# A change to a kernel

A Trainium2 kernel in raw Bass for eight cores. Each change is traced through the code before it is run; then its result is given, and at the end why.

## The inputs

From the reference program:

~~~python
kernel_name = 'mk_seq_postln_d1_jaxref_1024_1a40e1'
def setup_inputs(seed: int = 0):
    np.random.seed(seed)
    _w = jnp.asarray
    def _L0_attn_setup():
        import jax, jax.numpy as jnp
        import numpy as np
        import math
        B, N, E, D = (4, 8192, 1024, 64)
        key = jax.random.key(seed)
        kx, kq, kk, kv, ko = jax.random.split(key, 5)
        x = jax.random.normal(kx, (B, N, E), dtype=jnp.float32)
        wq = jnp.sign(jax.random.normal(kq, (D, E), dtype=jnp.float32)) / math.sqrt(E)
        wk = jnp.sign(jax.random.normal(kk, (D, E), dtype=jnp.float32)) / math.sqrt(E)
        wv = jnp.sign(jax.random.normal(kv, (D, E), dtype=jnp.float32)) / math.sqrt(E)
        wo = jnp.sign(jax.random.normal(ko, (E, D), dtype=jnp.float32)) / math.sqrt(D)
        return {'x': x, 'wq': wq, 'wk': wk, 'wv': wv, 'wo': wo}
    _L0_attn_in = _L0_attn_setup()
    def _L0_ffn_setup():
        import jax, jax.numpy as jnp
        import numpy as np
        D_IN, D_HID = (1024, 4096)
        def _ternary(key, shape):
            return jax.random.randint(key, shape, -1, 2).astype(jnp.float32)
        def _tlin(x, w, s):
            return jnp.einsum('bsi,oi->bso', x, w) * s
        key = jax.random.key(seed)
        ks = jax.random.split(key, 12)
        inv = lambda fan: 1.0 / np.sqrt(fan).astype(np.float32)
        return {'x': jax.random.normal(ks[0], (4, 2048, D_IN), dtype=jnp.float32), 'w1_w': _ternary(ks[1], (D_HID, D_IN)), 'w1_s': jax.random.uniform(ks[2], (D_HID,), dtype=jnp.float32) * inv(D_IN), 'w2_w': _ternary(ks[3], (D_HID, D_IN)), 'w2_s': jax.random.uniform(ks[4], (D_HID,), dtype=jnp.float32) * inv(D_IN), 'h1_w': _ternary(ks[5], (D_HID, D_HID)), 'h1_s': jax.random.uniform(ks[6], (D_HID,), dtype=jnp.float32) * inv(D_HID), 'h2_w': _ternary(ks[7], (D_HID, D_HID)), 'h2_s': jax.random.uniform(ks[8], (D_HID,), dtype=jnp.float32) * inv(D_HID), 'w3_w': _ternary(ks[9], (D_IN, D_HID)), 'w3_s': jax.random.uniform(ks[10], (D_IN,), dtype=jnp.float32) * inv(D_HID)}
    _L0_ffn_in = _L0_ffn_setup()
    _d = {
        "L0_attn_x": _L0_attn_in["x"],
        "L0_attn_wq": _L0_attn_in["wq"],
        "L0_attn_wk": _L0_attn_in["wk"],
        "L0_attn_wv": _L0_attn_in["wv"],
        "L0_attn_wo": _L0_attn_in["wo"],
        "L0_ffn_w1_w": _L0_ffn_in["w1_w"],
        "L0_ffn_w1_s": _L0_ffn_in["w1_s"],
        "L0_ffn_w2_w": _L0_ffn_in["w2_w"],
        "L0_ffn_w2_s": _L0_ffn_in["w2_s"],
        "L0_ffn_h1_w": _L0_ffn_in["h1_w"],
        "L0_ffn_h1_s": _L0_ffn_in["h1_s"],
        "L0_ffn_h2_w": _L0_ffn_in["h2_w"],
        "L0_ffn_h2_s": _L0_ffn_in["h2_s"],
        "L0_ffn_w3_w": _L0_ffn_in["w3_w"],
        "L0_ffn_w3_s": _L0_ffn_in["w3_s"],
    }
    _x0 = _d["L0_attn_x"]
    _d["L0_attn_x"] = jax.random.normal(jax.random.fold_in(jax.random.key(seed), 1), (1, 16384, 1024), dtype=_x0.dtype)
    del _x0
    return _d
~~~

## The kernel

This version passes the check below. Parts that the changes do not touch are left out, as marked.

~~~python
import math
import numpy as np
import concourse.bass as bass
import concourse.mybir as mybir
from concourse.bass_utils import run_bass_kernel_spmd
from contextlib import ExitStack
F32 = mybir.dt.float32
BF16 = mybir.dt.bfloat16
AF = mybir.ActivationFunctionType
ALU = mybir.AluOpType
NTOK = 16384
E = 1024
EC = E // 128
D = 64
H = 4096
HC = H // 128
OWN = 2048
NG = NTOK // 512
HALF = 1024
CH = 2048
NS = 2
# ... lines 22 to 28 stand in the diff
W3BEGIN = (3, 1, 2, 0)
# ... lines 30 to 42 stand in the diff
    def din(name, shape):
        return nc.dram_tensor(name, shape, F32, kind="ExternalInput").ap()
# ... lines 45 to 48 left out
    w12 = din("w12", [32, 128, CH])
    h1 = din("h1", [64, 128, CH])
    h2 = din("h2", [64, 128, CH])
    w3 = din("w3", [16, 128, CH])
    scv = din("scv", [128, 128])
    s3v = din("s3v", [128, E])
# ... lines 55 to 60 stand in the diff
        return EE(nc.sbuf_tensor(name, shape, dt))
    def sem(name):
        return EE(nc.semaphore(name))
    def sems(name, n):
        return [sem(f"{name}{i}") for i in range(n)]
    R0 = sb("R0", [128, 4 * 8192], BF16)
    R1 = sb("R1", [128, 2 * 8192], BF16)
    S = sb("S", [128, 40960], BF16)
    WST = sb("WST", [128, NS * CH], F32)
    WR = sb("WR", [128, 3 * UNIT], BF16)
    T3 = sb("T3", [128, 1536], F32)
    SC = sb("SC", [128, 128], F32)
# ... lines 73 to 80 left out
    RS = sb("RS", [128, 32], F32)
    NMR = sb("NMR", [128, 32], F32)
    P = [EE(nc.psum_tensor(f"P{i}", [128, 1024], F32)) for i in range(4)]
    R0F = R0[:].bitcast(F32)
    R1F = R1[:].bitcast(F32)
    SF = S[:].bitcast(F32)
# ... lines 87 to 104 left out
    X1T = R1[:, 0:8192]
# ... lines 106 to 110 left out
    def w3b(j):
        return S[:, j * CH:(j + 1) * CH]
    S3B = SF[:, 16384:17408]
    TS = T3[:, 0:1024]
# ... lines 115 to 117 left out
    T_22 = T3[:, 1024:1536]
# ... lines 119 to 122 left out
    def r0(hi, g, ic, n=1):
        q = (2 * hi + g) * 8192 + ic * 512
        return R0[:, q:q + 512 * n]
    def r1(hi, ic, n=1):
        return R1[:, hi * 8192 + ic * 512:hi * 8192 + (ic + n) * 512]
    def asum_at(u, f, i, n=1):
        o = u * 10240 + f * 2048 + i * 512
        return S[:, o:o + 512 * n]
# ... lines 131 to 138 left out
    s_xzl, s_xzs = sems("s_xzl", 3), sems("s_xzs", 3)
    s_x1ts, s_x1tl, s_x1c = sem("s_x1ts"), sem("s_x1tl"), sem("s_x1c")
    s_att, s_sum, s_mm2, s_sq, s_var, s_sd, s_rs, s_nmr, s_x1b, s_ln, s_tp, s_te = (
        sem("s_att"), sem("s_sum"), sem("s_mm2"), sem("s_sq"), sem("s_var"), sem("s_sd"),
        sem("s_rs"), sem("s_nmr"), sem("s_x1b"), sem("s_ln"), sem("s_tp"), sem("s_te"))
    s_lna, s_yl = sem("s_lna"), sem("s_yl")
    s_nmb, s_ssb = sem("s_nmb"), sem("s_ssb")
    s_tv = sem("s_tv")
    s_wl, s_cast = sems("s_wl", 4), sem("s_cast")
    s_m1, s_sil, s_hv = sem("s_m1"), sem("s_sil"), sem("s_hv")
    s_wc, s_wa, s_ws, s_sa = sem("s_wc"), sem("s_wa"), sem("s_ws"), sem("s_sa")
    s_un, s_pr = sem("s_un"), sem("s_pr")
    s_k1, s_k3, s_d1, s_d2, s_d3, s_d6, s_c, s_gel = (
# ... lines 152 to 171 stand in the diff
    def chunk_done(h, c):
        return c + 5 if h == 0 and c < 4 else 64 * h + 2 * c + 2
    def wait_unit(eng, h, n):
        pi, u = n // 4, n % 4
        if u == 3:
            eng.wait_ge(s_pr, 7 * (32 * h + pi + 1))
        else:
            eng.wait_ge(s_un, 3 * (32 * h + pi) + u + 1)
    with nc.Block() as block:
        @block.gpsimd
        def _(g):
            g.memset(CST[:], EPS).then_inc(s_eps, 1)
            g.memset(IDB[:], 0.0).then_inc(s_id, 1)
            g.wait_ge(s_id, 1)
# ... lines 186 to 191 stand in the diff
                if g >= 4:
                    s_.wait_ge(s_xc, g - 3)
                if g < NG - 1:
                    s_.dma_start(out=xst(g), in_=xg[g]).then_inc(s_xl[g % 4], 16)
                else:
                    for i in range(4):
# ... lines 198 to 219 stand in the diff
            load_x(0)
            s_.dma_start(out=WST[0:D, CH:CH + E], in_=wot).then_inc(s_wol, 16)
            for g in range(1, 4):
                load_x(g)
            s_.dma_start(out=SC[:], in_=scv).then_inc(s_scl, 16)
# ... lines 225 to 229 left out
            load_xnat(4)
            load_xnat(5)
# ... lines 232 to 239 stand in the diff
            for u in range(21, 24):
                s_.wait_ge(s_xzs[u % 3], 16 * (u // 3 + 1))
            s_.wait_ge(s_yl, 16)
        @block.tensor
        def _(t):
            def attn(k, dst):
                for e in range(2):
                    mm = t.matmul(dst[:, e * 512:(e + 1) * 512], qt(k),
# ... lines 248 to 271 left out
            def energy(g):
                t.wait_ge(s_kve, g + 1)
                for i in range(4):
                    mm = t.matmul(P[2][0:D, 0:D], kvb(g, i * 128 + 64, i * 128 + 128),
                                  kvb(g, i * 128, i * 128 + 64),
                                  start=(g == 0 and i == 0), stop=(g == NG - 1 and i == 3))
                mm.then_inc(s_en, 1)
            def keep_busy(n, dst=P[3][:, 512:1024]):
                for _ in range(n):
# ... lines 281 to 295 stand in the diff
                    if m == 4 and h == 0:
# ... lines 297 to 308 stand in the diff
                            t.wait_ge(s_sum, 5)
                            attn(6, P[0])
                        if w == 0 and h == 0 and (m == 2 or m == 3):
                            turn_first(2 * m)
                            turn_first(2 * m + 1)
                        if w == 0 and h == 0 and 8 <= m < 40:
                            k = 8 + (m - 8) // 4
                            if m % 4 == 0:
                                t.wait_ge(s_te, k - 2)
                                attn(k, P[3])
                            if m % 4 == 3:
                                turn(k)
                    mm.then_inc(s_m1, 1)
# ... lines 322 to 334 stand in the diff
                    if pi == 1:
                        t.wait_ge(s_hv, 64 * h + 64)
                    else:
                        t.wait_ge(s_gel, 4 * (Q - 1))
                elif j - 1 == J1:
# ... lines 340 to 350 left out
            def operand(st, f, ic):
                if f == -1:
                    return r1(0, ic) if st else r0(0, 0, ic)
                if f == -2:
                    return r1(1, ic) if st else r0(1, 1, ic)
                return asum_at(ic // 4, f, ic % 4)
            def hidden(h, st):
                for q in range(16):
# ... lines 359 to 374 stand in the diff
                            if u == 3:
                                mm.then_inc(s_pr, 1)
                        if u < 3:
                            mm.then_inc(s_un, 1)
            def last(h):
                def product(tile, ic, e):
                    return t.matmul(P[W3PAIR[tile % 4]][:, e * 512:(e + 1) * 512],
                                    r0(ic // 16, tile // 4, ic % 16)[:, (tile % 4) * 128:
                                                                     (tile % 4 + 1) * 128],
                                    w3b(ic // 2)[:, (ic % 2) * E + e * 512:
# ... lines 385 to 391 stand in the diff
                        t.wait_ge(s_k1, Q)
                    if tile == 1:
# ... lines 394 to 399 left out
                    for ic in range(4):
                        for e in range(2):
# ... lines 402 to 412 stand in the diff
                            mm = product(tile, ic, e)
                    mm.then_inc(s_w3, 1)
                for tile in range(4, 8):
                    t.wait_ge(s_sum, 16 + 8 * h + tile - 3)
                    if h == 1 and tile == 7:
                        for e in range(2):
                            for ic in range(HC):
                                mm = product(tile, ic, e)
# ... lines 421 to 481 left out
            for k in range(3, 6):
                t.wait_ge(s_sum, k - 2)
                attn(k, pair(k))
            keep_busy(14)
            for j in range(4):
# ... lines 487 to 492 stand in the diff
        @block.scalar
        def _(s):
            def square(k, z, dump):
                s.wait_ge(s_sum, k + 1)
                s.activation(dump, z, AF.Square, bias=0.0, scale=1.0,
                             accum_out=SSQ[:, k:k + 1]).then_inc(s_sq, 1)
            def root(k, n=1):
                s.wait_ge(s_var, (k + 4) // 4 if n == 4 else k - 5)
                s.activation(SD[:, k:k + n], VAR[:, k:k + n], AF.Sqrt, bias=CST[:, 0:1],
                             scale=1.0).then_inc(s_sd, 1)
# ... lines 503 to 540 left out
            def final_halves():
                k, u = 31, 23
                for e in range(2):
                    s.wait_ge(s_sum, k + 1 + e)
                    s.activation(x1b(e)[:, 0:512], xz(u)[:, e * 512:(e + 1) * 512], AF.Square,
                                 bias=0.0, scale=1.0,
# ... lines 547 to 549 left out
                s.activation(xz(u)[:, 512:1024], xz(u)[:, 512:1024], AF.Identity,
                             bias=NMR[:, k:k + 1], scale=RS[:, k:k + 1]).then_inc(s_lna, 1)
# ... lines 552 to 567 stand in the diff
                    if h == 0 and (m == 2 or m == 3):
                        put_first(2 * m)
                        put_first(2 * m + 1)
                    if h == 0 and 8 <= m < 40 and m % 4 == 3:
                        prep(8 + (m - 8) // 4)
# ... lines 573 to 581 stand in the diff
                        square(k, xz(k - 8), DUMP)
                        root(k)
                    if h == 0 and m % 4 == 1 and m // 4 < 8:
                        k = m // 4
                        s.wait_ge(s_sum, k + 1)
                        s.dma_start(out=x1s[k * 128:(k + 1) * 128, :],
# ... lines 588 to 594 stand in the diff
                s.activation(dst, b, AF.Gelu, bias=0.0,
                             scale=SC[:, 64 + 32 * st + oc:65 + 32 * st + oc]).then_inc(s_gel, 1)
            def hidden(h, st):
                if st == 0:
                    for u in range(8 * h + 5, 8 * h + 8):
                        s.wait_ge(s_xzs[u % 3], 16 * (u // 3 + 1))
                for q in range(16):
# ... lines 602 to 610 stand in the diff
                    if Q >= 1:
                        s.wait_ge(s_c, 4 * Q)
                    s.copy(T_S1, bank(pi, J1)).then_inc(s_k1, 1)
                    s.wait_ge(s_pr, 7 * Q + J3 + 1)
                    s.copy(T_S3, bank(pi, J3)).then_inc(s_k3, 1)
# ... lines 616 to 635 left out
            for gr in range(2):
# ... lines 637 to 641 left out
                s.activation(x1p(k), xnat(k), AF.Identity, bias=NMR[:, k:k + 1],
                             scale=RS[:, k:k + 1]).then_inc(s_x1c, 1)
# ... lines 644 to 647 left out
            load_xz(0)
# ... lines 649 to 654 stand in the diff
                s.dma_start(out=S3B, in_=s3v).then_inc(s_s3l, 16)
                load_xz(8 + 8 * h)
                load_xz(9 + 8 * h)
                for tile in range(8):
# ... lines 659 to 663 left out
                    if h == 0 and tile == 0:
                        s.wait_ge(s_x1ts, 16)
                        s.dma_start(out=X1T, in_=x1t).then_inc(s_x1tl, 16)
# ... lines 667 to 683 stand in the diff
                v.scalar_tensor_tensor(MM[:, k:k + n], NM[:, k:k + n], 1.0 / (E * E),
                                       NM[:, k:k + n], ALU.mult, ALU.mult).then_inc(s_mm2, 1)
                v.wait_ge(s_sq, k + n)
                v.wait_ge(s_mm2, i)
                v.scalar_tensor_tensor(VAR[:, k:k + n], SSQ[:, k:k + n], 1.0 / E,
                                       MM[:, k:k + n], ALU.mult,
                                       ALU.subtract).then_inc(s_var, 1)
# ... lines 691 to 734 left out
            def final_norm(h, tile):
                k = 16 + 8 * h + tile
                u = 8 + 8 * h + tile
                statistics(k, 1)
                factors(k, 1)
                v.tensor_scalar(xz(u), xz(u), RS[:, k:k + 1], NMR[:, k:k + 1], ALU.mult,
                                ALU.add).then_inc(s_ln, 1)
# ... lines 742 to 771 left out
            def total(out, a, b, op):
                return v.tensor_tensor(out, a, b, op)
            def sums(h, p):
                v.wait_ge(s_hv, 64 * h + max(4 * p + 4, 8 if h == 0 else 0))
                if h == 0 and p == 4:
                    v.wait_ge(s_xns, 64)
                if h == 0 and p == 8:
                    v.wait_ge(s_xns, 128)
                if h == 0 and p == 12:
                    v.wait_ge(s_x1ts, 16)
                a11, a12, a21, a22 = r0(0, 0, p), r0(0, 1, p), r0(1, 0, p), r0(1, 1, p)
                u, i = p // 4, p % 4
                total(asum_at(u, 0, i), a11, a22, ALU.add)
                total(asum_at(u, 1, i), a12, a22, ALU.subtract)
                total(asum_at(u, 2, i), a21, a11, ALU.subtract)
                total(asum_at(u, 3, i), a11, a12, ALU.add)
                total(asum_at(u, 4, i), a21, a22, ALU.add).then_inc(s_sa, 1)
            def sums4(h, u):
                wait_unit(v, h, 60 + u)
                v.wait_ge(s_gel, 4 * (32 * h + 4 * u + 4))
                a11, a12, a21, a22 = (r1(0, 4 * u, 4), r0(0, 1, 4 * u, 4), r0(1, 0, 4 * u, 4),
                                      r1(1, 4 * u, 4))
                total(asum_at(u, 0, 0, 4), a11, a22, ALU.add)
                total(asum_at(u, 1, 0, 4), a12, a22, ALU.subtract)
# ... lines 796 to 809 stand in the diff
                                      bank(pi, J7))
                v.wait_ge(s_k1, Q + 1)
                v.wait_ge(s_pr, 7 * Q + J2 + 1)
                if Q >= 1:
                    v.wait_ge(s_c, 4 * Q)
                total(T_22, T_S1, m2, ALU.subtract).then_inc(s_d1, 1)
# ... lines 816 to 823 left out
                v.wait_ge(s_pr, 7 * Q + J6 + 1)
                v.wait_ge(s_d2, Q + 1)
                total(m6, T_22, m6, ALU.add).then_inc(s_c, 1)
                v.wait_ge(s_pr, 7 * Q + J5 + 1)
                total(T_S1, T_S1, m5, ALU.subtract).then_inc(s_d6, 1)
                v.wait_ge(s_d6, Q + 1)
# ... lines 830 to 877 stand in the diff
            for g in range(NG):
# ... lines 879 to 908 left out
            add_first(6, P[0])
            add_first(7, P[1])
            statistics(4, 4)
            cast(0, 2)
            factors(4, 4)
# ... lines 914 to 924 stand in the diff
                    final_norm(h, tile)
                if h == 0:
                    for c in range(3):
                        cast(1, c)
# ... lines 929 to 933 left out
def kernel(**inputs):
    def arr(k):
        return np.asarray(inputs[k], dtype=np.float32)
    x = arr("L0_attn_x").reshape(NTOK, E)
    xg = np.ascontiguousarray(
        x.reshape(NG, 512, EC, 128).transpose(0, 3, 2, 1)).reshape(NG, 128, 4096)
    kqv = np.concatenate([arr("L0_attn_wk"), arr("L0_attn_wv"), arr("L0_attn_wq")], axis=0)
    kqv = kqv.reshape(192, EC, 128).transpose(2, 1, 0).reshape(128, EC * 192)
    def cols(k):
# ... lines 943 to 959 stand in the diff
            arr("L0_ffn_w3_w").reshape(E, 16, 2, 128).transpose(1, 3, 2, 0)).reshape(16, 128, CH),
        "scv": np.ascontiguousarray(np.concatenate(
            [cols("L0_ffn_w1_s"), cols("L0_ffn_w2_s"), cols("L0_ffn_h1_s"),
             cols("L0_ffn_h2_s")], axis=1)),
        "s3v": np.ascontiguousarray(np.broadcast_to(arr("L0_ffn_w3_s")[None, :], (128, E))),
# ... lines 965 to 977 left out
~~~

## The check

Each version is built for the chip and then run in the instruction-level simulator with its race detector on. The run must end, and the outputs must be finite and agree with the reference within bounds. A version can fail by a data race, a semaphore race, a deadlock, NaN or inf, wrong values, a read of memory that it has not written, or a refusal by the build. The simulator fills memory that was never written with NaN and refuses most reads of bytes that still belong to an earlier tile.

## Change 1, to the kernel above

~~~diff
--- before.py
+++ after.py
@@ -22,7 +22,6 @@
 NB = 5
 CTX_SCALE = math.sqrt(3.0 / D)
 EPS = 1e-5
-PER_HALF = 176
 FIRST = [(m % 4, m // 4) for m in range(8)]
 TURNS = (0, 3, 1, 2, 4, 7, 5, 6)
 W3PAIR = (2, 0, 1, 3)
@@ -30,13 +29,36 @@
 PRODUCTS = ((6, 0), (0, 1), (5, -1), (1, 2), (3, 3), (4, -2), (2, 4))
 J1, J3, J2, J4, J6, J5, J7 = range(7)
 UNIT = 7 * 512
-def slot_of(c):
-    j = c - 160
-    return c % 2 if j < 5 else (2, 3, 1, 0)[(j - 5) % 4]
-SLOT = [slot_of(n % PER_HALF) for n in range(2 * PER_HALF)]
+DIRECT = 3
+PREPARED = HC - DIRECT
+SEVEN = (J2, J3, J1, J4, J5, J6, J7)
+PAIR1 = (2, 0, 1, 2, 3, 0)
+def ring_of(h):
+    r = []
+    for n in range(128):
+        if h == 0 and n % 4 == 2 and 2 <= n // 4 < 2 + PREPARED:
+            r.append(("e", n // 4 - 2 + DIRECT))
+        r.append(("u", n))
+    return r
+RING = [ring_of(0), ring_of(1)]
+TURN = [{entry: r for r, entry in enumerate(RING[h])} for h in range(2)]
+CAST0 = (0, len(RING[0]))
+def staged_of(h):
+    a = [("a", c) for c in range(HC if h == 0 else DIRECT)]
+    return a + RING[h] + [("w", j) for j in range(16)]
+STAGED = [(h, kind, i) for h in range(2) for kind, i in staged_of(h)]
+AT = {entry: n for n, entry in enumerate(STAGED)}
+def slot_of(n):
+    h, kind, i = STAGED[n]
+    if kind == "w" and i >= 5:
+        return (2, 3, 1 - h, h)[(i - 5) % 4]
+    return (n - AT[h, "a", 0] + 1 - h) % 2
+SLOT = [slot_of(n) for n in range(len(STAGED))]
 BEFORE = [max([p for p in range(n) if SLOT[p] == SLOT[n]], default=-1)
-          for n in range(2 * PER_HALF)]
-LOADS = [SLOT[:n + 1].count(SLOT[n]) for n in range(2 * PER_HALF)]
+          for n in range(len(STAGED))]
+LOADS = [SLOT[:n + 1].count(SLOT[n]) for n in range(len(STAGED))]
+def cast_number(h, kind, i):
+    return 48 * h + i + 1 + ((HC, DIRECT)[h] if kind == "w" else 0)
 _CACHE = {}
 def build():
     nc = bass.Bass("TRN2", target_bir_lowering=False, dynamic_dma_scratch_size=2048)
@@ -55,6 +77,7 @@
     y = nc.dram_tensor("y", [OWN, E], F32, kind="ExternalOutput").ap()
     x1s = nc.dram_tensor("x1s", [OWN, E], F32).ap()
     x1t = nc.dram_tensor("x1t", [128, EC * HALF], BF16).ap()
+    w12p = nc.dram_tensor("w12p", [HC, 128, UNIT], BF16).ap()
     ctx = ExitStack()
     EE = ctx.enter_context
     def sb(name, shape, dt):
@@ -152,20 +175,48 @@
         sem("s_k1"), sem("s_k3"), sem("s_d1"), sem("s_d2"), sem("s_d3"), sem("s_d6"),
         sem("s_c"), sem("s_gel"))
     s_w3, s_s3 = sem("s_w3"), sem("s_s3")
+    s_sp, s_wp, s_fs = sem("s_sp"), sems("s_wp", 3), sem("s_fs")
+    s_q1, s_q2, s_q3, s_q4, s_q5, s_q6, s_q7 = (
+        sem("s_q1"), sem("s_q2"), sem("s_q3"), sem("s_q4"), sem("s_q5"), sem("s_q6"), sem("s_q7"))
+    s_sn1, s_sn2, s_sn3, s_t, s_v, s_c21, s_c12, s_c22, s_x, s_y, s_c11 = (
+        sem("s_sn1"), sem("s_sn2"), sem("s_sn3"), sem("s_t"), sem("s_v"), sem("s_c21"),
+        sem("s_c12"), sem("s_c22"), sem("s_x"), sem("s_y"), sem("s_c11"))
+    s_sl1, s_sl2 = sem("s_sl1"), sem("s_sl2")
     WRF = WR[:].bitcast(F32)
     def wst(n):
         i = SLOT[n]
         return WST[:, i * CH:(i + 1) * CH] if i < 2 else WRF[:, (i - 2) * CH:(i - 1) * CH]
-    def wr1(c):
-        return WR[:, ((c + 3) % NB) * CH:((c + 3) % NB + 1) * CH]
-    def wru(n, f, k=1):
-        return WR[:, (n % 3) * UNIT + f * 512:(n % 3) * UNIT + (f + k) * 512]
+    def wr1(h, c):
+        o = c * UNIT if h else ((c + 3) % NB) * CH
+        return WR[:, o:o + CH]
+    def wru(h, r, f, k=1):
+        o = (r + 2 * h) % 3 * UNIT + f * 512
+        return WR[:, o:o + k * 512]
+    def wrp(c, f, k=1):
+        return WR[:, (c % 3) * UNIT + f * 512:(c % 3) * UNIT + (f + k) * 512]
+    def x1f(f, i):
+        if f in (-1, 1):
+            return X1T[:, i * HALF + (512 if f == 1 else 0):i * HALF + (1024 if f == 1 else 512)]
+        if f in (-2, 2):
+            return X1T[:, (4 + i) * HALF + (512 if f == -2 else 0):
+                       (4 + i) * HALF + (1024 if f == -2 else 512)]
+        o = 8192 + {0: 1, 3: 2, 4: 0}[f] * 2048 + i * 512
+        return R1[:, o:o + 512]
+    def sbank(c, j):
+        b = (7 * (c - DIRECT) + SEVEN.index(j) + 3) % 8
+        return P[b // 2][:, (b % 2) * 512:(b % 2) * 512 + 512]
+    def sm1(k):
+        return R1F[:, 7168 + (k % 2) * 512:7168 + (k % 2) * 512 + 512]
+    def sm2(k):
+        return SF[:, 16384 + (k % 2) * 512:16384 + (k % 2) * 512 + 512]
+    def sm3(k):
+        return SF[:, 17408 + (k % 2) * 512:17408 + (k % 2) * 512 + 512]
     def stage1_part(h, m):
         return FIRST[m] if h == 0 and m < 8 else (m // 2, m % 2)
     def out_chunk(c):
         return c // 2 + 16 * (c % 2)
-    def pair(m):
-        return P[(m + 2) % 3]
+    def pair(m, h=0):
+        return P[PAIR1[m]] if h else P[(m + 2) % 3]
     def bank(pi, j):
         b = (7 * pi + j + 6) % 8
         return P[b // 2][:, (b % 2) * 512:(b % 2) * 512 + 512]
@@ -186,6 +237,23 @@
             g.affine_select(out=IDB[:], in_=IDB[:], compare_op=ALU.not_equal, fill=1.0,
                             base=0, pattern=[[-1, 128]],
                             channel_multiplier=1).then_inc(s_id, 1)
+            for c in range(DIRECT, HC):
+                k = c - DIRECT
+                g.wait_ge(s_sn2, k + 1)
+                g.wait_ge(s_sn3, k + 1)
+                if k >= 1:
+                    g.wait_ge(s_y, k)
+                g.tensor_tensor(T_22, sm3(k), sm2(k), ALU.subtract).then_inc(s_t, 1)
+                g.wait_ge(s_sn1, k + 1)
+                g.wait_ge(s_t, k + 1)
+                g.tensor_tensor(sm1(k), sm1(k), T_22, ALU.add).then_inc(s_v, 1)
+                g.wait_ge(s_c21, k + 1)
+                g.wait_ge(s_c12, k + 1)
+                g.wait_ge(s_v, k + 1)
+                g.tensor_tensor(T_22, sm2(k), sm3(k), ALU.subtract).then_inc(s_x, 1)
+                g.wait_ge(s_c22, k + 1)
+                g.wait_ge(s_x, k + 1)
+                g.tensor_tensor(sm1(k), sm1(k), T_22, ALU.add).then_inc(s_y, 1)
         @block.sync
         def _(s_):
             def load_x(g):
@@ -198,22 +266,32 @@
                         s_.dma_start(out=xst(g)[:, i * 1024:(i + 1) * 1024],
                                      in_=xg[g][:, i * 1024:(i + 1) * 1024]).then_inc(s_xe[i], 16)
             def load_chunk(n):
-                h, c = n // PER_HALF, n % PER_HALF
-                src = (w12[c] if c < 32 else h1[c - 32] if c < 96 else
-                       h2[c - 96] if c < 160 else w3[c - 160])
+                h, kind, i = STAGED[n]
+                src = (h1[i] if i < 64 else h2[i - 64]) if kind == "u" else \
+                    w3[i] if kind == "w" else w12[i]
                 if n < NS:
                     s_.wait_ge(s_kc, 2)
-                elif c == 165 or c == 166:
+                elif kind == "w" and (i == 5 or i == 6):
                     s_.wait_ge(s_pr, 224 * (h + 1))
                 else:
-                    ph, pc = BEFORE[n] // PER_HALF, BEFORE[n] % PER_HALF
-                    if pc < 32:
-                        s_.wait_ge(s_cast, 48 * ph + pc + 1)
-                    elif pc < 160:
-                        s_.wait_ge(s_wc, 128 * ph + pc - 31)
+                    ph, pk, p = STAGED[BEFORE[n]]
+                    if pk == "a" or pk == "w":
+                        s_.wait_ge(s_cast, cast_number(ph, pk, p))
                     else:
-                        s_.wait_ge(s_cast, 48 * ph + pc - 127)
+                        s_.wait_ge(s_wc, CAST0[ph] + TURN[ph][pk, p] + 1)
                 s_.dma_start(out=wst(n), in_=src).then_inc(s_wl[SLOT[n]], 16)
+            def store_prepared(c):
+                r = TURN[0]["e", c]
+                s_.wait_ge(s_ws, r + 1)
+                s_.dma_start(out=w12p[c], in_=wru(0, r, 0, 7)).then_inc(s_sp, 16)
+            def load_prepared(c):
+                if c < 2 * DIRECT:
+                    s_.wait_ge(s_m1, 64 + 2 * (c - DIRECT) + 2)
+                else:
+                    s_.wait_ge(s_q7, c - 2 * DIRECT + 1)
+                if c == DIRECT:
+                    s_.wait_ge(s_sp, 16 * PREPARED)
+                s_.dma_start(out=wrp(c, 0, 7), in_=w12p[c]).then_inc(s_wp[c % 3], 16)
             def load_xnat(t):
                 s_.dma_start(out=xnat(t), in_=xn[t * 128:(t + 1) * 128, :]).then_inc(s_xn[t], 16)
             s_.dma_start(out=WST[:, 0:1536], in_=kqv).then_inc(s_kql, 16)
@@ -232,8 +310,13 @@
             load_chunk(1)
             load_xnat(6)
             load_xnat(7)
-            for n in range(NS, 2 * PER_HALF):
+            for n in range(NS, len(STAGED)):
+                if STAGED[n] == (1, "u", 0):
+                    for c in range(DIRECT, HC):
+                        load_prepared(c)
                 load_chunk(n)
+                if STAGED[n - 2][1] == "e":
+                    store_prepared(STAGED[n - 2][2])
             s_.wait_ge(s_ln, 16)
             s_.dma_start(out=y[OWN - 128:OWN, 0:512],
                          in_=xz(23)[:, 0:512]).then_inc(s_xzs[2], 16)
@@ -281,15 +364,17 @@
                     t.matmul(dst, KQVB[:, 0:128], KQVB[:, 512:1024],
                              start=True, stop=True)
             def stage1(h):
-                for m in range(64):
+                for m in range((64, 2 * DIRECT)[h]):
                     c, g = stage1_part(h, m)
                     M = 64 * h + m
                     if g == 0:
                         t.wait_ge(s_cast, 48 * h + c + 1)
-                    if m >= 3:
+                    if m < 3:
+                        t.wait_ge(s_sum, ((4, 7, 8), (21, 22, 23))[h][m])
+                    elif h == 1 and m == 4:
+                        t.wait_ge(s_sum, 24)
+                    else:
                         t.wait_ge(s_hv, M - 2)
-                    else:
-                        t.wait_ge(s_sum, ((4, 7, 8), (21, 22, 23))[h][m])
                     if m == 0 and h == 0:
                         t.wait_ge(s_te, 2)
                         t.wait_ge(s_tv, 2)
@@ -297,12 +382,13 @@
                         t.wait_ge(s_te, 6)
                     if m == 0 and h == 1:
                         t.wait_ge(s_x1tl, 16)
-                    W = wr1(c)
-                    ps = pair(m)
+                    W = wr1(h, c)
+                    ps = pair(m, h)
                     for w in range(2):
                         for e in range(EC):
+                            b = ((0, 2), (3, 1))[w][e // 4]
                             mm = t.matmul(ps[:, w * 512:(w + 1) * 512],
-                                          W[:, w * 1024 + e * 128:w * 1024 + (e + 1) * 128],
+                                          W[:, b * 512 + e % 4 * 128:b * 512 + e % 4 * 128 + 128],
                                           X1T[:, e * HALF + g * 512:e * HALF + g * 512 + 512],
                                           start=(e == 0), stop=(e == EC - 1))
                         if w == 0 and h == 0 and m == 0:
@@ -322,13 +408,68 @@
                     if h == 0 and m == 0:
                         t.wait_ge(s_sum, 6)
                         attn(7, P[1])
+            def seven():
+                def product(c, j):
+                    b, f = PRODUCTS[j]
+                    for i in range(4):
+                        mm = t.matmul(sbank(c, j), wrp(c, b)[:, i * 128:(i + 1) * 128],
+                                      x1f(f, i), start=(i == 0), stop=(i == 3))
+                    return mm
+                for c in range(DIRECT, HC):
+                    k = c - DIRECT
+                    t.wait_ge(s_wp[c % 3], 16 * (c // 3))
+                    if k == 0:
+                        t.wait_ge(s_hv, 64 + 3)
+                    elif k >= 2:
+                        t.wait_ge(s_sl1, k - 1)
+                    product(c, J2).then_inc(s_q2, 1)
+                    if k == 0:
+                        t.wait_ge(s_hv, 64 + 4)
+                        t.wait_ge(s_fs, 3)
+                    else:
+                        t.wait_ge(s_sn2, k)
+                    product(c, J3).then_inc(s_q3, 1)
+                    if k >= 1:
+                        t.wait_ge(s_sn3, k)
+                    product(c, J1).then_inc(s_q1, 1)
+                    if k == 0:
+                        t.wait_ge(s_hv, 64 + 5)
+                        t.wait_ge(s_fs, 4)
+                    else:
+                        t.wait_ge(s_sn1, k)
+                    product(c, J4).then_inc(s_q4, 1)
+                    if k >= 1:
+                        t.wait_ge(s_c21, k)
+                    product(c, J5).then_inc(s_q5, 1)
+                    if k == 0:
+                        t.wait_ge(s_hv, 64 + 6)
+                    else:
+                        t.wait_ge(s_c12, k)
+                    product(c, J6).then_inc(s_q6, 1)
+                    if k == 0:
+                        t.wait_ge(s_fs, 5)
+                    else:
+                        t.wait_ge(s_hv, 64 + 2 * c - 1)
+                    product(c, J7).then_inc(s_q7, 1)
             def wait_bank(h, pi, j):
                 Q = 32 * h + pi
-                if pi == 0 and j < 2:
-                    if h == 0:
-                        t.wait_ge(s_te, 14)
+                if pi == 0 and h == 1:
+                    if j == 0:
+                        t.wait_ge(s_sl1, PREPARED - 1)
+                    elif j == 1:
+                        t.wait_ge(s_sn2, PREPARED)
+                    elif j == 2:
+                        t.wait_ge(s_sn3, PREPARED)
+                    elif j == 3:
+                        t.wait_ge(s_sn1, PREPARED)
+                    elif j == 4:
+                        t.wait_ge(s_c21, PREPARED)
+                    elif j == 5:
+                        t.wait_ge(s_c12, PREPARED)
                     else:
-                        t.wait_ge(s_sum, 24)
+                        t.wait_ge(s_hv, 64 + 63)
+                elif pi == 0 and j < 2:
+                    t.wait_ge(s_te, 14)
                 elif pi == 0:
                     t.wait_ge(s_hv, 64 * h + (62, 62, 63, 63, 64)[j - 2])
                 elif j == 0:
@@ -359,16 +500,18 @@
                     pi = 16 * st + q
                     for u in range(4):
                         n = 4 * pi + u
-                        t.wait_ge(s_ws, 128 * h + n + 1)
+                        r = TURN[h]["u", n]
+                        t.wait_ge(s_ws, CAST0[h] + r + 1)
                         if q == 0:
-                            t.wait_ge(s_sa, 20 * h + (17 + u if st else 4 * u + 4))
+                            t.wait_ge(s_sa, 21 * h + (17 + u if st else 4 * u + 4)
+                                      - (h if st == 0 and u < 3 else 0))
                         for j in range(7):
                             b, f = PRODUCTS[j]
                             if u == 0:
                                 wait_bank(h, pi, j)
                             for i in range(4):
                                 mm = t.matmul(bank(pi, j),
-                                              wru(n, b)[:, i * 128:(i + 1) * 128],
+                                              wru(h, r, b)[:, i * 128:(i + 1) * 128],
                                               operand(st, f, 4 * u + i),
                                               start=(u == 0 and i == 0),
                                               stop=(u == 3 and i == 3))
@@ -385,7 +528,7 @@
                                                  (ic % 2) * E + e * 512 + 512],
                                     start=(ic == 0), stop=(ic == HC - 1))
                 Q = 32 * (h + 1)
-                t.wait_ge(s_cast, 48 * h + 34)
+                t.wait_ge(s_cast, cast_number(h, "w", 1))
                 for tile in W3BEGIN:
                     if tile == 3:
                         t.wait_ge(s_gel, 4 * Q - 4)
@@ -402,11 +545,11 @@
                             product(tile, ic, e)
                 for ic in range(4, 28):
                     if ic % 2 == 0:
-                        t.wait_ge(s_cast, 48 * h + 32 + ic // 2 + 1)
+                        t.wait_ge(s_cast, cast_number(h, "w", ic // 2))
                     for tile in range(4):
                         for e in range(2):
                             product(tile, ic, e)
-                t.wait_ge(s_cast, 48 * h + 48)
+                t.wait_ge(s_cast, cast_number(h, "w", 15))
                 for tile in range(4):
                     for ic in range(28, HC):
                         for e in range(2):
@@ -487,6 +630,8 @@
                 turn_first(j)
             for h in range(2):
                 stage1(h)
+                if h == 1:
+                    seven()
                 hidden(h, 0)
                 hidden(h, 1)
                 last(h)
@@ -552,16 +697,23 @@
                 s.wait_ge(s_lna, 1)
                 s.dma_start(out=y[(u - 8) * 128:(u - 7) * 128, 512:1024],
                             in_=xz(u)[:, 512:1024]).then_inc(s_yl, 16)
-            def cast_unit(h, n):
-                c = PER_HALF * h + 32 + n
-                s.wait_ge(s_wl[SLOT[c]], 16 * LOADS[c])
-                if n >= 3:
-                    wait_unit(s, h, n - 3)
+            def cast_unit(h, r):
+                kind, i = RING[h][r]
+                n = AT[h, kind, i]
+                s.wait_ge(s_wl[SLOT[n]], 16 * LOADS[n])
+                if r >= 3:
+                    pk, p = RING[h][r - 3]
+                    if pk == "u":
+                        wait_unit(s, h, p)
+                    else:
+                        s.wait_ge(s_sp, 16 * (p - DIRECT + 1))
+                elif h == 0:
+                    s.wait_ge(s_m1, chunk_done(h, (28, 30, 31)[r]))
                 else:
-                    s.wait_ge(s_m1, chunk_done(h, (28, 30, 31)[n]))
-                s.copy(wru(n, 0, 4), wst(c)).then_inc(s_wc, 1)
+                    s.wait_ge(s_q7, PREPARED - 2 + r)
+                s.copy(wru(h, r, 0, 4), wst(n)).then_inc(s_wc, 1)
             def stage1(h):
-                for m in range(64):
+                for m in range((64, 2 * DIRECT)[h]):
                     c, g = stage1_part(h, m)
                     oc = out_chunk(c)
                     M = 64 * h + m
@@ -573,9 +725,9 @@
                     s.wait_ge(s_m1, M + 1)
                     if M >= 2:
                         s.wait_ge(s_hv, M - 1)
-                    s.activation(TS[:, (m % 2) * 512:(m % 2 + 1) * 512], pair(m)[:, 0:512],
+                    s.activation(TS[:, (m % 2) * 512:(m % 2 + 1) * 512], pair(m, h)[:, 0:512],
                                  AF.Silu, bias=0.0, scale=SC[:, oc:oc + 1]).then_inc(s_sil, 1)
-                    if h == 1 and m == 3:
+                    if h == 1 and m == 1:
                         final(0, 7)
                     if h == 0 and 8 <= m < 40 and m % 4 == 0:
                         k = 8 + (m - 8) // 4
@@ -588,7 +740,37 @@
                                     in_=xnat(k)).then_inc(s_xns, 16)
                     if m == 61:
                         cast_unit(h, 0)
-                cast_unit(h, 1)
+                if h == 0:
+                    cast_unit(h, 1)
+            def seven():
+                def silu11(c):
+                    k = c - DIRECT
+                    oc = out_chunk(c)
+                    s.wait_ge(s_c11, k + 1)
+                    s.wait_ge(s_hv, 64 + 2 * c)
+                    s.activation(TS[:, 0:512], sbank(c, J7), AF.Silu, bias=0.0,
+                                 scale=SC[:, oc:oc + 1]).then_inc(s_sl1, 1)
+                for c in range(DIRECT, HC):
+                    k = c - DIRECT
+                    oc = out_chunk(c)
+                    s.wait_ge(s_q2, k + 1)
+                    s.wait_ge(s_hv, 64 + 2 * c - 2)
+                    s.copy(sm2(k), sbank(c, J2)).then_inc(s_sn2, 1)
+                    s.wait_ge(s_q3, k + 1)
+                    if k >= 2:
+                        s.wait_ge(s_sl2, k - 1)
+                    s.copy(sm3(k), sbank(c, J3)).then_inc(s_sn3, 1)
+                    s.wait_ge(s_q1, k + 1)
+                    s.copy(sm1(k), sbank(c, J1)).then_inc(s_sn1, 1)
+                    if k >= 1:
+                        silu11(c - 1)
+                    if c >= HC - 2:
+                        cast_unit(1, c - HC + 2)
+                    s.wait_ge(s_c12, k + 1)
+                    s.wait_ge(s_hv, 64 + 2 * c - 1)
+                    s.activation(TS[:, 512:1024], sm3(k), AF.Silu, bias=0.0,
+                                 scale=SC[:, oc:oc + 1]).then_inc(s_sl2, 1)
+                silu11(HC - 1)
             def gelu(h, st, q, half, dst, b, i):
                 s.wait_ge(s_c, 4 * (32 * h + 16 * st + q) + i)
                 oc = 16 * half + q
@@ -602,9 +784,12 @@
                     pi = 16 * st + q
                     Q = 32 * h + pi
                     for u in range(4):
-                        n = 4 * pi + u
-                        if n + 2 < 128:
-                            cast_unit(h, n + 2)
+                        n = 4 * pi + u + 2
+                        if n < 128:
+                            r = TURN[h]["u", n]
+                            if RING[h][r - 1][0] == "e":
+                                cast_unit(h, r - 1)
+                            cast_unit(h, r)
                     s.wait_ge(s_pr, 7 * Q + J1 + 1)
                     if pi == 0:
                         s.wait_ge(s_hv, 64 * (h + 1))
@@ -649,6 +834,8 @@
             load_xz(1)
             for h in range(2):
                 stage1(h)
+                if h == 1:
+                    seven()
                 hidden(h, 0)
                 hidden(h, 1)
                 s.wait_ge(s_pr, 224 * (h + 1))
@@ -667,17 +854,18 @@
         @block.vector
         def _(v):
             def cast(h, c):
-                n = PER_HALF * h + c
+                n = AT[h, "a", c]
                 v.wait_ge(s_wl[SLOT[n]], 16 * LOADS[n])
-                if c >= 160:
-                    wait_unit(v, h, 124 + (c - 160) // 5)
-                    v.tensor_copy(w3b(c - 160), wst(n)).then_inc(s_cast, 1)
-                    return
                 if c >= NB:
                     v.wait_ge(s_m1, chunk_done(h, c - NB))
                 elif h == 1:
                     v.wait_ge(s_pr, 224)
-                v.tensor_copy(wr1(c), wst(n)).then_inc(s_cast, 1)
+                v.tensor_copy(wr1(h, c), wst(n)).then_inc(s_cast, 1)
+            def cast_w3(h, j):
+                n = AT[h, "w", j]
+                v.wait_ge(s_wl[SLOT[n]], 16 * LOADS[n])
+                wait_unit(v, h, 124 + j // 5)
+                v.tensor_copy(w3b(j), wst(n)).then_inc(s_cast, 1)
             def statistics(k, n):
                 i = k // 4 + 1 if n == 4 else k - 5
                 v.wait_ge(s_sum, k + n)
@@ -796,14 +984,14 @@
                 total(asum_at(u, 2, 0, 4), a21, a11, ALU.subtract)
                 total(asum_at(u, 3, 0, 4), a11, a12, ALU.add)
                 total(asum_at(u, 4, 0, 4), a21, a22, ALU.add).then_inc(s_sa, 1)
-            def weight_sums(h, n):
-                N = 128 * h + n + 1
+            def weight_sums(h, r):
+                N = CAST0[h] + r + 1
                 v.wait_ge(s_wc, N)
-                total(wru(n, 4, 2), wru(n, 0, 2), wru(n, 2, 2), ALU.add).then_inc(s_wa, 1)
-                total(wru(n, 6), wru(n, 0), wru(n, 1), ALU.add)
+                total(wru(h, r, 4, 2), wru(h, r, 0, 2), wru(h, r, 2, 2), ALU.add).then_inc(s_wa, 1)
+                total(wru(h, r, 6), wru(h, r, 0), wru(h, r, 1), ALU.add)
                 v.wait_ge(s_wa, N)
-                total(wru(n, 2), wru(n, 2), wru(n, 1), ALU.subtract)
-                total(wru(n, 3), wru(n, 3), wru(n, 0), ALU.subtract).then_inc(s_ws, 1)
+                total(wru(h, r, 2), wru(h, r, 2), wru(h, r, 1), ALU.subtract)
+                total(wru(h, r, 3), wru(h, r, 3), wru(h, r, 0), ALU.subtract).then_inc(s_ws, 1)
             def combine(h, pi):
                 Q = 32 * h + pi
                 m2, m4, m5, m6, m7 = (bank(pi, J2), bank(pi, J4), bank(pi, J5), bank(pi, J6),
@@ -830,48 +1018,136 @@
                 total(m5, T_S3, m5, ALU.add).then_inc(s_c, 1)
                 v.wait_ge(s_pr, 7 * Q + J7 + 1)
                 total(m7, T_S1, m7, ALU.add).then_inc(s_c, 1)
-            def stage1(h):
+            def gate(m, h):
+                c, g = stage1_part(h, m)
+                oc = out_chunk(c)
+                v.wait_ge(s_sil, 64 * h + m + 1)
+                v.scalar_tensor_tensor(
+                    r0(oc // 16, g, oc % 16), pair(m, h)[:, 512:1024], SC[:, 32 + oc:33 + oc],
+                    TS[:, (m % 2) * 512:(m % 2 + 1) * 512], ALU.mult,
+                    ALU.mult).then_inc(s_hv, 1)
+            def stage1_first():
                 for m in range(64):
-                    c, g = stage1_part(h, m)
-                    oc = out_chunk(c)
-                    M = 64 * h + m
-                    v.wait_ge(s_sil, M + 1)
-                    v.scalar_tensor_tensor(
-                        r0(oc // 16, g, oc % 16), pair(m)[:, 512:1024], SC[:, 32 + oc:33 + oc],
-                        TS[:, (m % 2) * 512:(m % 2 + 1) * 512], ALU.mult,
-                        ALU.mult).then_inc(s_hv, 1)
-                    if h == 1 and m == 3:
-                        final_norm(0, 7)
-                    if h == 0 and m < 8:
+                    c, g = stage1_part(0, m)
+                    gate(m, 0)
+                    if m < 8:
                         if m == 0 or m >= 4 and m < 7:
                             cast(0, 3 if m == 0 else m)
                     elif g == 0 and c + 3 < 32:
-                        cast(h, c + 3)
-                    if h == 0 and 8 <= m < 40 and m % 4 == 0:
+                        cast(0, c + 3)
+                    if 8 <= m < 40 and m % 4 == 0:
                         prep(8 + (m - 8) // 4)
                     if m == 9:
-                        sums(h, 0)
+                        sums(0, 0)
                     if m % 4 == 1 and m >= 9:
-                        sums(h, m // 4 - 1)
+                        sums(0, m // 4 - 1)
                     if m == 61:
-                        weight_sums(h, 0)
-                weight_sums(h, 1)
-                sums(h, 15)
+                        weight_sums(0, 0)
+                weight_sums(0, 1)
+                sums(0, 15)
+            def x1_sums(f):
+                if f == 0 or f == 3:
+                    v.wait_ge(s_x1tl, 16)
+                    v.wait_ge(s_xzs[1 if f == 0 else 2], 80)
+                elif f == 4:
+                    v.wait_ge(s_xzs[0], 96)
+                else:
+                    v.wait_ge(s_m1, 64 + 2 * DIRECT)
+                for i in range(4):
+                    a, b, op = {0: (-1, -2, ALU.add), 1: (1, -2, ALU.subtract),
+                                2: (2, -1, ALU.subtract), 3: (-1, 1, ALU.add),
+                                4: (2, -2, ALU.add)}[f]
+                    last = total(x1f(f, i), x1f(a, i), x1f(b, i), op)
+                last.then_inc(s_fs, 1)
+            def sums_second(p):
+                v.wait_ge(s_hv, 64 + 4 * p + 4)
+                a11, a12, a21, a22 = r0(0, 0, p), r0(0, 1, p), r0(1, 0, p), r0(1, 1, p)
+                u, i = p // 4, p % 4
+                total(asum_at(u, 0, i), a11, a22, ALU.add)
+                if u < 3:
+                    total(asum_at(u, 1, i), a12, a22, ALU.subtract)
+                    total(asum_at(u, 2, i), a21, a11, ALU.subtract)
+                total(asum_at(u, 3, i), a11, a12, ALU.add)
+                total(asum_at(u, 4, i), a21, a22, ALU.add).then_inc(s_sa, 1)
+            def sums_left():
+                a11, a12, a21, a22 = (r0(0, 0, 12, 4), r0(0, 1, 12, 4), r0(1, 0, 12, 4),
+                                      r0(1, 1, 12, 4))
+                v.wait_ge(s_y, PREPARED)
+                v.wait_ge(s_sl2, PREPARED)
+                total(asum_at(3, 1, 0, 4), a12, a22, ALU.subtract)
+                total(asum_at(3, 2, 0, 4), a21, a11, ALU.subtract).then_inc(s_sa, 1)
+            def stage1_second():
+                for m in range(2 * DIRECT - 1):
+                    gate(m, 1)
+                    if m == 1:
+                        final_norm(0, 7)
+                    if m == 2 or m == 3:
+                        x1_sums(0 if m == 2 else 3)
+                x1_sums(1)
+                x1_sums(2)
+                gate(2 * DIRECT - 1, 1)
+                x1_sums(4)
+            def seven():
+                def c11(c):
+                    k = c - DIRECT
+                    v.wait_ge(s_q7, k + 1)
+                    v.wait_ge(s_y, k + 1)
+                    total(sbank(c, J7), sm1(k), sbank(c, J7), ALU.add).then_inc(s_c11, 1)
+                def gate11(c):
+                    k = c - DIRECT
+                    oc = out_chunk(c)
+                    v.wait_ge(s_sl1, k + 1)
+                    v.wait_ge(s_c21, k + 1)
+                    v.scalar_tensor_tensor(
+                        r0(oc // 16, 0, oc % 16), sm2(k), SC[:, 32 + oc:33 + oc],
+                        TS[:, 0:512], ALU.mult, ALU.mult).then_inc(s_hv, 1)
+                for c in range(DIRECT, HC):
+                    k = c - DIRECT
+                    oc = out_chunk(c)
+                    if c == HC - 1:
+                        weight_sums(1, 0)
+                    if k >= 1:
+                        c11(c - 1)
+                    v.wait_ge(s_q4, k + 1)
+                    v.wait_ge(s_t, k + 1)
+                    total(sm2(k), sm2(k), sbank(c, J4), ALU.add).then_inc(s_c21, 1)
+                    if k >= 1:
+                        gate11(c - 1)
+                    v.wait_ge(s_q5, k + 1)
+                    total(sm3(k), sm3(k), sbank(c, J5), ALU.add).then_inc(s_c12, 1)
+                    v.wait_ge(s_q6, k + 1)
+                    v.wait_ge(s_v, k + 1)
+                    total(sbank(c, J6), sm1(k), sbank(c, J6), ALU.add).then_inc(s_c22, 1)
+                    if c == DIRECT or c % 2 == 0:
+                        sums_second(0 if c == DIRECT else c // 2 - 1)
+                    v.wait_ge(s_sl2, k + 1)
+                    v.wait_ge(s_c22, k + 1)
+                    v.scalar_tensor_tensor(
+                        r0(oc // 16, 1, oc % 16), sbank(c, J6), SC[:, 32 + oc:33 + oc],
+                        TS[:, 512:1024], ALU.mult, ALU.mult).then_inc(s_hv, 1)
+                c11(HC - 1)
+                weight_sums(1, 1)
+                gate11(HC - 1)
+                sums_second(15)
+                sums_left()
             def hidden(h, st):
                 for q in range(16):
                     for u in range(4):
-                        n = 64 * st + 4 * q + u
+                        n = 64 * st + 4 * q + u + 2
                         if st == 1 and q == 0 and u < 2:
                             sums4(h, u + 2)
-                        if n + 2 < 128:
-                            weight_sums(h, n + 2)
+                        if n < 128:
+                            r = TURN[h]["u", n]
+                            if RING[h][r - 1][0] == "e":
+                                weight_sums(h, r - 1)
+                            weight_sums(h, r)
                         if st == 0 and q == 15 and (u == 1 or u == 2):
                             sums4(h, u - 1)
                         if st == 1 and q == 15 and u == 2:
-                            cast(h, 160)
-                            cast(h, 161)
+                            cast_w3(h, 0)
+                            cast_w3(h, 1)
                         if st == 1 and q == 15 and u == 3:
-                            cast(h, 162)
+                            cast_w3(h, 2)
                     combine(h, 16 * st + q)
             v.wait_ge(s_kql, 16)
             v.tensor_copy(KQVB, WST[:, 0:1536]).then_inc(s_kc, 1)
@@ -914,11 +1190,15 @@
             for k in range(4, 7):
                 apply_first(k)
             for h in range(2):
-                stage1(h)
+                if h == 0:
+                    stage1_first()
+                else:
+                    stage1_second()
+                    seven()
                 hidden(h, 0)
                 hidden(h, 1)
                 for j in range(3, 16):
-                    cast(h, 160 + j)
+                    cast_w3(h, j)
                 v.wait_ge(s_s3l, 16 * (h + 1))
                 for tile in range(7):
                     final_sum(h, tile)
@@ -943,17 +1223,18 @@
         return arr(k).reshape(-1, 128).T
     def stage1_chunks(k):
         a = arr(k).reshape(2, 16, 128, EC, 128).transpose(1, 0, 4, 3, 2)
-        return a.reshape(HC, 128, 1024)
+        return a.reshape(HC, 128, 2, 512)
     def hidden_units(k):
         a = arr(k).reshape(2, 16, 128, 2, 4, 4, 128).transpose(1, 4, 6, 0, 3, 5, 2)
         a = np.stack([a[:, :, :, 0, 0], a[:, :, :, 1, 1], a[:, :, :, 0, 1], a[:, :, :, 1, 0]],
                      axis=3)
         return np.ascontiguousarray(a).reshape(64, 128, CH)
+    w1, w2 = stage1_chunks("L0_ffn_w1_w"), stage1_chunks("L0_ffn_w2_w")
+    w12 = np.concatenate([w1[:, :, 0], w2[:, :, 1], w1[:, :, 1], w2[:, :, 0]], axis=2)
     base = {
         "kqv": np.ascontiguousarray(kqv),
         "wot": np.ascontiguousarray(arr("L0_attn_wo").T),
-        "w12": np.ascontiguousarray(np.concatenate(
-            [stage1_chunks("L0_ffn_w1_w"), stage1_chunks("L0_ffn_w2_w")], axis=2)),
+        "w12": w12,
         "h1": hidden_units("L0_ffn_h1_w"),
         "h2": hidden_units("L0_ffn_h2_w"),
         "w3": np.ascontiguousarray(
~~~

### Trace

1. Hunks in order.
 - Constants: `PER_HALF` becomes `STAGED`/`AT`/`RING`/`TURN`/`CAST0`, with new slots.
 - DRAM `w12p`.
 - Semaphores `s_sp`, `s_wp`, `s_fs`, `s_q1..7`, `s_sn*`, `s_c*` and others. Views `wr1`, `wru`, `wrp`, `x1f`, `sbank`, `sm1..3`, `pair(m,h)`.
 - GpSimd: two subtracts and two adds per chunk on `sm1..3`, `T_22`.
 - Sync: `load_chunk`, `store_prepared`, `load_prepared`.
 - Tensor: short stage 1 for h=1, `seven`, `wait_bank`, new `s_ws`/`s_sa` counts, cast counts.
 - Scalar: `cast_unit`, `seven`, `final(0,7)` at m=1.
 - Vector: `cast_w3`, `x1_sums`, `sums_second`, `sums_left`, `seven`.
 - Host: `w12` reordered into four 512-column blocks.

2. Staging slots. For h=0 the ring has 128+29=157 entries, so `("w",0)` is n=189, slot 190%2=0. w4 is slot 0, then w5..w8 use 2,3,1,0. w15 is slot 1 and w12 slot 0. For h=1, a0 is slot 0 and a1 slot 1. Its w0 is 131%2=1, w3 is 0, w4 is 1, w7 is 0. Each reload waits for the cast of `BEFORE[n]`, except w5 and w6, which wait for `s_pr`. `cast_number(0,"w",15)`=48 and `cast_number(1,"w",0)`=52, which is 48+3+1. The counts close.

3. Can two stores in flight meet `s_sp`? An "e" entry at turn r is followed by the next at r+5. `cast_unit` at r+3 waits `s_sp >= 16*(p-DIRECT+1)`, and the next store waits for `s_ws` of r+5, which follows that cast. Only one store is open at a time, so full counts of 16 are sound under the Trainium skill's page on DMA. `load_prepared(3)` waits 16*29, so the DRAM write precedes the read.

4. WR reuse for h=1. `wr1(1,c)` sits at c*UNIT. `load_prepared(3)` waits `s_m1` 66, the end of chunk 0; c=4 waits 68, c=5 waits 70; c=6 waits `s_q7` 1; c=31 waits 26. `s_wp[c%3]` reaches 16 for c=3..5, matching `16*(c//3)`. Unit turn 0 uses slot 2, last held by c=29, k=26: `s_q7>=27`. Turn 1, slot 0, waits 28; turn 2, slot 1, waits 29. The slots close.

5. PSUM, h=1. Pairs P2,P0,P1 wait `s_sum` 21,22,23; m=3 (P2) waits `s_hv` 65; m=4 (P3) waits `s_sum` 24; m=5 (P0) waits 67. In `seven`, k=0: J2 is bank 3 (m=2, hv 67), J3 and J1 are banks 4,5 (m=3, hv 68), J4 and J5 are 6,7 (hv 69), J6 and J7 are 0,1 (hv 70). k=1: J2 is bank 2, free; J3 takes bank 3 after `s_sn2` 1; J7 takes bank 0 after hv 71, which is the first gate of c=3. k=2: J2 takes bank 1 after `s_sl1` 1. k=28: the banks are 7,0,1,2,3,4,5. `wait_bank(1,0,j)` for banks 6,7,0..4 waits sl1 28, sn2, sn3, sn1, c21, c12 at 29 and hv 127. Each names the last reader of its bank. Bank 5 waits hv 128 at pi=1, after `gate11(31)`, which waits `s_sl1` 29.

6. Could `seven` deadlock? For c=4 the Scalar engine copies J2, J3 and J1 before `silu11(3)`. Vector does `c11(3)` needing q7 1 and y 1; y(0) needs c22(0) and x(0), both earlier. `c21(4)` needs t(1), which needs only the copies and y(0). Tensor J2 of k needs sl1 k-1, two chunks back. No cycle appears.

7. Scratch. `sm1` is R1 elements 14336..16383; x1 sums use 8192..14335. `sm2`/`sm3` are S 32768..36863, which are exactly `asum_at(3,1)` and `asum_at(3,2)`; `sums_left` writes those after `s_y` 29 and `s_sl2` 29. The reuse of `sm2(k)` waits hv 64+2c-2 (c=5: 72, `gate11(3)`); `sm3` waits `s_sl2` k-1, with x(k-2) finished through y, c11, sl1 and q2. `T_22` is handed from t to v to x to y in turn by waits. GpSimd touches SBUF only, so no PSUM rule is broken.

8. `s_sa` counts. h=0 gives 20. For h=1, stage 1 gives 16+1, so u=0..2 wait 24, 28, 32 and u=3 waits 37; the next stage starts at 38 = 21+17. `sums_second(1)` at c=4 waits hv 72, just raised by `gate11(3)`. The largest, p=15, waits 128 after the last gate. No stall.

9. Algebra of the host blocks. The order is w1k0, w2k1, w1k1, w2k0, that is W11, W22, W12, W21. Direct chunks use `((0, 2), (3, 1))`: w1 then w2, right. `weight_sums` gives b4=W11+W12, b5=W22+W21, b6=W11+W22, b2=W12-W22, b3=W21-W11. The outputs formed are C22=M1-M2+M3+M6, C21=M2+M4, C12=M3+M5, C11=M1+M4-M5+M7. These are the Strassen identities, and M7 must be (W12-W22)(B21+B22).

10. Do the x1 operands match? `x1f(-1)`=B11, `x1f(1)`=B12, `x1f(2)`=B21, `x1f(-2)`=B22. Sums 1 and 2 are in place, because `x1f(1,i)` and `x1f(2,i)` are the X1T slices themselves. `stage1_second` runs 0 and 3 first (fine, they need B11, B12, B22), then `x1_sums(1)`, then `x1_sums(2)`, which makes `x1f(2)`=B21-B11. Only then comes `x1_sums(4)`, with `4: (2, -2, ADD)`. It reads the overwritten slice and yields B21-B11+B22.
 Could anything restore B11? No line reloads X1T or adds B11: `x1f(4)` is read only by J7. So M7, and with it C11, carries an extra -(W12-W22)B11 in all 29 prepared chunks for group 0 of the second half.

11. How large is this? The extra term sums 512 products with weight variance 4/3, as much energy as the true pre-activation (1024 at 2/3). The silu input is therefore off by its own size. The input scales shrink later layers: pre-activations near 0.47, the gated product near 0.11, after two GELU layers near 0.007, and the FFN output near 0.003 against a normalised residual near 1. The final deviation is finite, a few thousandths rms and perhaps 0.02 at its peak, on 512 tokens per core. The bounds are not printed, so whether they catch it is uncertain.

12. Do the x1 sums race with earlier owners? xz slot 1 (u=1,4,7,10,13) reaches 80, slot 2 reaches 80, slot 0 (u=0,3,...,15) reaches 96, matching the waits. In-place sums wait `s_m1` 70, after the last direct matmul. The products wait `s_fs` 3, 4, 5 for f=1, 2, 4. Ordering is sound; only the value is wrong.

13. Weighing: slots, banks, semaphores and progress close. The one fault found is certain on every schedule: sum 4 built from an already replaced B21. It gives finite wrong numbers, with no race or stall. The forecast is wrong values; the remaining chance of passing lies in the small weight of the FFN in the output.

Verdict before the run: it gives wrong values (chance of passing: 33 in 100).

### Result

The version failed with a data race.

~~~text
RaceCondition: Single-core race (core 0)
READ(R1) without proper synchronization with prior op WRITE(R1) which is DVE instruction #1283, but this READ is only synchronized with DVE instructions through #1273.
Prior Instruction I-19313 : DVE TensorTensor out=[dt.bfloat16@R1_set+4096:[[16384, 128], [1, 512]]] in=[dt.bfloat16@R1_set+4096:[[16384, 128], [1, 512]], dt.bfloat16@R1_set:[[16384, 128], [1, 512]]] op=AluOpType.subtract 
Current Instruction I-19320 : DVE TensorTensor out=[dt.bfloat16@R1_set+8192:[[16384, 128], [1, 512]]] in=[dt.bfloat16@R1_set+4096:[[16384, 128], [1, 512]], dt.bfloat16@R1_set+4608:[[16384, 128], [1, 512]]] op=AluOpType.add 
~~~

## Trying a fix

Step 10 found this fault. DVE #1283 is `x1_sums(2)` writing `x1f(2, 0)` at R1+4096; I-19320 is `x1_sums(4)` reading it beside R1+4608. Sum 4 must precede sum 2, and the `s_fs` count before J4 must follow.

~~~diff
--- before.py
+++ after.py
@@ -435,5 +435,5 @@
                     if k == 0:
                         t.wait_ge(s_hv, 64 + 5)
-                        t.wait_ge(s_fs, 4)
+                        t.wait_ge(s_fs, 5)
                     else:
                         t.wait_ge(s_sn1, k)
@@ -1085,7 +1085,7 @@
                         x1_sums(0 if m == 2 else 3)
                 x1_sums(1)
+                x1_sums(4)
                 x1_sums(2)
                 gate(2 * DIRECT - 1, 1)
-                x1_sums(4)
             def seven():
                 def c11(c):
~~~

Sum 4 now reads the loaded B21 and B22, so both the missing wait and the wrong operand go. Sum 2 becomes increment 5, which J4 awaits; J3 keeps 3 and J7 is covered. `s_xzs[0]` reaches 96 from `final(0, 7)`, issued before gate 5, so no cycle forms. Sum 2 overwrites what sum 4 read on the same engine, as sum 1 does after sum 3. A race later in `seven` could still show. Chance of passing: 82 in 100.

The patched version passed the check.

The run confirms that the race is gone and the outputs are within bounds; the patched version was not run on a chip. The patch cures the fault, ordering and operand alike. Sum 4 now stands ahead of the m=5 gate, and J4 also waits for it, so it can no longer overlap J4 to J6. J7's own `t.wait_ge(s_fs, 5)` is now redundant but harmless. The two edits were not tested apart.

## Why change 1 failed

The deciding rule is the message's: same-engine order alone does not cover a Vector read-after-write. The Trainium skill's VectorE page agrees that DRAIN does not. Before the change no in-place X1T sum existed, and `sums` read gate outputs behind a Vector wait on `s_hv`.

That page finds one intervening Vector op enough, and four lie between, so stale bytes are unlikely on a chip. The chip is harmed anyway: in order, J7 gets B21-B11+B22. Whether the bounds would catch that is not run.

The trace in hindsight. Step 12 went wrong: "Ordering is sound; only the value is wrong." It tested the sums against xz stores and Tensor reads, but not Vector against itself, on the very read that step 10 had found.

The `f == 4` branch waits only for `s_xzs[0]`. The same diff makes `gate11` wait on `s_c21` before Vector reads `sm2(k)`, which Vector itself wrote in place; that is the needed pattern where the new value is wanted.

Step 13 repeats the error with "no race or stall" and forecast a value failure, which the bounds might have let pass, while it missed a certain race.

Step 10's wrong J7 operand is real. The patched version does not have it, because sum 4 now precedes sum 2. Step 11's error sizes are estimates that no run shows.

To carry over. When a change makes sums in place, check each later read of the replaced slice twice: does it want the old value, and if it wants the new one, does the reading engine, even where it is the engine that wrote the slice, wait on a semaphore that covers the write (or, for its own write, stand behind an explicit drain)? The second question also holds for a slice that is not written in place.
